# A change to a kernel

A Trainium2 kernel in raw Bass for eight cores. Each change is traced through the code before it is run; then its result is given, and at the end why.

## The inputs

From the reference program:

~~~python
kernel_name = 'mk_adaln_d1_jaxref_1024_45a2c3'
~~~

The reference program's inputs, by name, type and shape, before any split over the cores:

~~~text
L0_attn_X: float32 [8, 2048, 1024]
L0_attn_Wq: float32 [1024, 1024]
L0_attn_Wk: float32 [1024, 1024]
L0_attn_Wv: float32 [1024, 1024]
L0_attn_W_G: float32 [1024, 1024]
L0_attn_W_O: float32 [1024, 1024]
L0_ffn_W1: float32 [1024, 4096]
L0_ffn_b1: float32 [4096]
L0_ffn_quantum_phases: float32 [4096]
L0_ffn_quantum_weights_real: float32 [4096]
L0_ffn_quantum_weights_imag: float32 [4096]
L0_ffn_W2: float32 [4096, 1024]
L0_ffn_b2: float32 [1024]
L0_c: float32 [8, 1024]
L0_wmod: float32 [1024, 6144]
~~~

## The kernel

This version passes the check below. Parts that the changes do not touch are left out, as marked.

~~~python
import numpy as np
import ml_dtypes
from contextlib import ExitStack
import concourse.bass as bass
import concourse.mybir as mybir
from concourse.bass_utils import run_bass_kernel_spmd
F32 = mybir.dt.float32
BF16 = mybir.dt.bfloat16
AF = mybir.ActivationFunctionType
ALU = mybir.AluOpType
AX = mybir.AxisListType
S, D, H, DH = 2048, 1024, 8, 128
DFF = 4096
NT = 4
NHEAD = NT * H
MAGIC = 12582912.0
PI_HI = float(np.float32(3.140625))
PI_LO = float(np.float32(np.pi - 3.140625))
GAMMAS = 1.0 - np.exp2(-5.0 - np.arange(8, dtype=np.float64))
GAMMA_C = [float(g ** 128) for g in GAMMAS]
def host_constants():
    cst = {}
    cst["id_bf"] = np.eye(128, dtype=np.float32).astype(ml_dtypes.bfloat16)
    n = np.arange(128, dtype=np.float64)
    keep = (n[None, :] >= n[:, None])
    cst["keep"] = keep.astype(np.float32)
    cst["cols"] = np.concatenate(
        [np.stack([GAMMAS[h] ** (-n) for h in range(8)], axis=1),
         np.full((128, 1), 1e-5),
         np.stack([1e-6 * 128.0 * GAMMAS[h] ** (-2.0 * n) for h in range(8)], axis=1)],
        axis=1).astype(np.float32)
    return cst
STREAM = [("ca", dk) for dk in range(8)] + [("sa", dk) for dk in range(8)]
N_EARLY = len(STREAM)
STREAM += [("x", 4 + i) for i in range(12)]
N_X = len(STREAM)
STREAM += [("x2", i) for i in range(16)]
ITEM = {key: i for i, key in enumerate(STREAM)}
MODSEG = {"sa": 0, "ca": 1, "ga": 2, "sb": 3, "cb": 4, "gb": 5}
COLUMN = {key: i for i, key in enumerate([(nm, k) for nm in ("ga", "sb", "cb", "gb") for k in range(8)])}
def stream_table():
    slot, nth, behind = [], [], {}
    count, last = [0] * 8, [None] * 8
    for i in range(len(STREAM)):
        s = i % 8 if i < N_EARLY else (i - N_EARLY) % 4 if i < N_X + 8 else (i - N_X) % 2
        slot.append(s)
        nth.append(count[s])
        if last[s] is not None:
            behind[i] = last[s]
        count[s] += 1
        last[s] = i
    return slot, nth, behind
def row_slot_table():
    place = {}
    for k in range(8):
        place[("ga", k)] = k
        place[("wo", k)] = k if k < 4 else k + 4
    for nm in ("sb", "cb"):
        for k in range(8):
            place[(nm, k)] = (0, 1, 8, 9)[k % 4]
    for k in range(8):
        place[("gb", k)] = (2, 3, 0, 1)[k % 4]
    table, count = {}, [0] * 12
    for key, slot in place.items():
        table[key] = (slot, count[slot])
        count[slot] += 1
    return table
WO_ORDER = (4, 5, 0, 1, 2, 3, 6, 7)
def vg_kind(t, j):
    first, second = ("g", "v") if t == 0 else ("v", "g")
    return (first if j < 8 else second), (j % 8) // 4, j % 4
HT_STEP = [[], [], [], [], [], [], [0, 1, 2], [3, 4, 5, 6, 7]]
MOD_STEP = [[], [], [0], [1], [2, 3], [4], [5, 6], [7]]
def bank_table():
    order = [("hT", 0, dk) for dk in range(8)] + [("vg", 0, j) for j in range(16)]
    first = len(order)
    for t in range(NT):
        for j in range(16 if t > 0 else 0):
            order.append(("vg", t, j))
        for s in range(8):
            n = 8 * t + s
            order.append(("q", n))
            order.append(("k", n))
            if t > 0:
                order.append(("wo", t - 1, s))
            if t == 0:
                order += [("hT", 1, dk) for dk in HT_STEP[s]]
    for fk in range(32):
        order.append(("w1", 0, fk))
        if 10 <= fk < 18:
            order.append(("wo", 3, fk - 10))
    wide = order.index(("wo", 3, 7)) + 1
    for t in range(NT):
        if t > 0:
            order += [("w1", t, fk) for fk in range(32)]
        if t == 0:
            order += [("w2", 0, m) for m in range(8)]
        else:
            for m in range(8):
                order.append(("w2", t, m))
    table, count = {}, [0] * 8
    for i, key in enumerate(order):
        b = i % 8 if i < first else (i - first) % 3 if i < wide else (i - wide + 3) % 8
        table[key] = (b, count[b])
        count[b] += 1
    return table, order
def build_program():
    nc = bass.Bass("TRN2", target_bir_lowering=False)
    X_h = nc.dram_tensor("L0_attn_X", [S, D], F32, kind="ExternalInput").ap()
    Wq_h = nc.dram_tensor("Wq_by_head", [D, D], F32, kind="ExternalInput").ap()
    Wk_h = nc.dram_tensor("Wk_by_head", [D, D], F32, kind="ExternalInput").ap()
    Wv_h = nc.dram_tensor("L0_attn_Wv", [D, D], F32, kind="ExternalInput").ap()
    Wg_h = nc.dram_tensor("L0_attn_W_G", [D, D], F32, kind="ExternalInput").ap()
    Wo_h = nc.dram_tensor("L0_attn_W_O", [D, D], F32, kind="ExternalInput").ap()
    W1_h = nc.dram_tensor("L0_ffn_W1", [D, DFF], F32, kind="ExternalInput").ap()
    W2_h = nc.dram_tensor("L0_ffn_W2", [DFF, D], F32, kind="ExternalInput").ap()
    vec_h = nc.dram_tensor("vecs", [128, 128], F32, kind="ExternalInput").ap()
    b2_h = nc.dram_tensor("L0_ffn_b2", [1, D], F32, kind="ExternalInput").ap()
    c_h = nc.dram_tensor("c_row", [1, D], F32, kind="ExternalInput").ap()
    wmT_h = nc.dram_tensor("wmod_T", [6 * D, D], F32, kind="ExternalInput").ap()
    cst_h = {}
    for name, arr in host_constants().items():
        dt = BF16 if arr.dtype == ml_dtypes.bfloat16 else F32
        cst_h[name] = nc.dram_tensor(name, list(arr.shape), dt, kind="ExternalInput").ap()
    x2_h = nc.dram_tensor("x2_scratch", [S, D], F32).ap()
    out_h = nc.dram_tensor("OUT", [S, D], F32, kind="ExternalOutput").ap()
    BASE = 16512
    def at(name, off, shape, dtype=F32):
        return nc.alloc_sbuf_tensor_at(name, shape, dtype, offset=BASE + off)
# ... lines 130 to 134 left out
    wo = at("wo", 65536, [128, 8, 1024], BF16)
# ... lines 136 to 143 left out
    A = 131072
# ... lines 145 to 162 left out
    slots += [at(f"slot{4 + i}", A + 8192 + 4096 * i, [128, 1024]) for i in range(4)]
    rows = [at("row0", 194560, [128, 1024]), at("row1", 202752, [128, 1024]),
            at("row2", 106496, [128, 1024]), at("row3", 110592, [128, 1024])]
    rows += [at(f"row{4 + i}", 65536 + 4096 * i, [128, 1024]) for i in range(4)]
    rows += [at(f"row{8 + i}", 172032 + 4096 * i, [128, 1024]) for i in range(2)]
    rows += [at(f"row{10 + i}", 163840 + 4096 * i, [128, 1024]) for i in range(2)]
    wvf = [at(f"wvf{k}", 65536 + 4096 * k if k < 4 else 98304 + 4096 * (k - 4), [128, 1024])
           for k in range(8)]
    diag = [at("diag0", 77824, [128, 8, 128]), at("diag1", 194560, [128, 8, 128])]
    xres = [at(f"xres{i}", 188416 + 2048 * i, [128, 512]) for i in range(3)]
    quant = at("quant", 188416, [128, 6, 96])
    gb = at("gb", 194560, [128, 1024])
    gbb2 = at("gbb2", 198656, [128, 1024])
    ga = at("ga", 198656, [128, 1024])
    u_b = [at(f"u{i}", 202752 + 1024 * i, [128, 512], BF16) for i in range(2)]
    t_b = [at(f"t{i}", 204800 + 2048 * i, [128, 512]) for i in range(2)]
    C = 208896
    id_bf = at("id_bf_sb", C, [128, 128], BF16)
    ones = at("ones_sb", C + 256, [128, 128])
# ... lines 182 to 203 left out
    gb_c = at("gb_c", C + 2496, [128, 8])
    sgn_c = at("sgn_c", C + 2528, [128, 8])
    dummy = at("dummy", C + 2560, [128, 2])
    b1_c = vecs[:, 0:32]
    hbuf = [hT0, hT1]
    def hT_of(tt):
        return hbuf[tt % 2] if tt < 4 else hT0
    slot_of, nth_of, behind = stream_table()
    row_of = row_slot_table()
    banks, order = bank_table()
    with ExitStack() as ctx:
        def sem(name):
            return ctx.enter_context(nc.semaphore(name))
        psum = [ctx.enter_context(nc.psum_tensor(f"pb{i}", [128, 512], F32)) for i in range(8)]
        s_vecs = sem("s_vecs_loaded")
        s_cols = sem("s_cols_loaded")
        s_keep = sem("s_keep_loaded")
        s_id = sem("s_identity_loaded")
        s_ones = sem("s_ones_written")
        s_b2 = sem("s_b2_loaded")
        s_crow = sem("s_c_row_loaded")
        s_crm = sem("s_c_row_spread_mm")
        s_maskg = sem("s_maskg_built")
        s_x0 = [sem(f"s_x0_{c}_loaded") for c in range(4)]
        s_x0v = sem("s_x0_var_ready")
        s_x0s = sem("s_x0_std_ready")
        s_x0n = sem("s_x0_normalised")
        s_h0 = sem("s_h0_modulated")
        s_ld = [sem(f"s_slot{i}_loaded") for i in range(8)]
        s_cons = sem("s_stream_item_used")
        s_ca1 = sem("s_first_scale_column_ready")
        s_hc = sem("s_h0_scaled")
        s_sab = sem("s_first_shift_spread")
        s_wvf = [sem(f"s_wvf{k}_loaded") for k in range(8)]
        s_vm = sem("s_wv_means_ready")
        s_wvl = sem("s_wv_left_half_centred_dve")
# ... lines 240 to 248 left out
        s_v = sem("s_dve_chain")
# ... lines 250 to 257 left out
        s_bcol = sem("s_second_mod_columns")
        s_wg = [sem(f"s_wg{k}_loaded") for k in range(8)]
        s_wqk = [sem(f"s_wqk_head{h}_loaded") for h in range(8)]
        s_w1 = [sem(f"s_w1q{q}_loaded") for q in range(4)]
        s_w2 = [sem(f"s_w2q{q}_loaded") for q in range(4)]
        s_sc = sem("s_scores_mm")
        s_ktp = sem("s_kT_mm")
        s_mask = sem("s_scores_masked")
        s_ktm = sem("s_kT_copied")
        s_kv = sem("s_kv_mm")
        s_m3 = sem("s_m123_ready")
        s_m4 = sem("s_m4_ready")
        s_mb = sem("s_mb_cast")
        s_mp = sem("s_mp_cast")
        s_av = sem("s_av_mm")
        s_gsq = sem("s_gn_squares")
        s_gstd = sem("s_gn_std")
        s_gated = sem("s_gated_ready")
        s_xl = [sem(f"s_xres{i}_loaded") for i in range(3)]
        s_st = [sem(f"s_xres{i}_stored") for i in range(3)]
        s_l2v = sem("s_ln2_var_ready")
        s_l2s = sem("s_ln2_std_ready")
        s_sin = sem("s_sin_ready")
        s_act = sem("s_act_ready")
        s_outr = sem("s_out_ready")
        s_tr = [sem(f"s_hpre{c}_transposed") for c in range(4)]
        s_gtr = [sem(f"s_gated{i}_transposed") for i in range(3)]
        s_h2 = sem("s_h_modulated_in_place")
        def wait_full(eng, key):
            b, u = banks[key]
            eng.wait_ge(s_full[b], u + 1)
        def wait_copied(eng, key):
            b, u = banks[key]
            eng.wait_ge(s_free[b], u + 1)
        def bank(key):
            return psum[banks[key][0]]
        def sem_full(key):
            return s_full[banks[key][0]]
        def sem_copied(key):
            return s_free[banks[key][0]]
        with nc.Block("blk") as blk:
            @blk.sync
            def _(sync):
                def issue(key):
                    kind, k = key
                    i = ITEM[key]
                    dst = slots[slot_of[i]]
                    if kind in MODSEG:
                        src = wmT_h[MODSEG[kind] * 1024 + k * 128:MODSEG[kind] * 1024 + (k + 1) * 128, :]
                    elif kind == "x":
                        src = X_h[k * 128:(k + 1) * 128, :]
                    else:
                        for e in (2 * k, 2 * k + 1):
                            sync.wait_ge(s_st[e % 3], 16 * (e // 3 + 1))
                        src = x2_h[k * 128:(k + 1) * 128, :]
                    if i in behind:
                        sync.wait_ge(s_cons, behind[i] + 1)
                    sync.dma_start(dst[:, :], src).then_inc(s_ld[slot_of[i]], 16)
                def res_load(n):
                    e = n % 32
                    rows, cs = slice((e // 2) * 128, (e // 2 + 1) * 128), slice((e % 2) * 512, (e % 2 + 1) * 512)
                    if n >= 32:
                        sync.wait_ge(s_st[e % 3], 16 * (e // 3 + 1))
                        src = x2_h[rows, cs]
                    else:
                        src = X_h[rows, cs]
                    sync.dma_start(xres[n % 3][:, :], src).then_inc(s_xl[n % 3], 16)
                def res_store(n):
                    e = n % 32
                    rows, cs = slice((e // 2) * 128, (e // 2 + 1) * 128), slice((e % 2) * 512, (e % 2 + 1) * 512)
                    if n < 32:
                        wait_copied(sync, ("wo", e // 8, e % 8))
                        dst = x2_h[rows, cs]
                    else:
                        sync.wait_ge(s_outr, e + 1)
                        dst = out_h[rows, cs]
                    sync.dma_start(dst, xres[n % 3][:, :]).then_inc(s_st[n % 3], 16)
                    if 3 <= n + 2 < 64:
                        sync.wait_ge(s_st[(n - 1) % 3], 16 * ((n - 1) // 3 + 1))
                        res_load(n + 2)
                def transposed(tt):
                    for c in range(4):
                        last = ("x", 4 * tt + c) if tt < 4 else ("x2", 4 * (tt - 4) + c)
                        sync.wait_ge(s_cons, ITEM[last] + 1)
                        sync.dma_start_transpose(hT_of(tt)[:, :, c * 128:(c + 1) * 128], hpre[:, c, :]
                                                 ).then_inc(s_tr[c], 16)
                def gated_transposed(n):
                    sync.wait_ge(s_gated, n + 1)
                    if n % 8 == 0 and n >= 16:
                        wait_full(sync, ("wo", n // 8 - 2, 7))
                    sync.dma_start_transpose(
                        gT[(n // 8) % 2][:, n % 8, :].rearrange("p (c d) -> p c d", c=4),
                        gated[n % 3][:, :, :].rearrange("p c d -> p (c d)")).then_inc(s_gtr[n % 3], 16)
                def first_x(c):
                    sync.dma_start(x0[c][:, :], X_h[c * 128:(c + 1) * 128, :]).then_inc(s_x0[c], 16)
                for c in range(4):
                    first_x(c)
                for dk in range(8):
                    issue(("ca", dk))
                for dk in range(8):
                    if dk < 4:
                        sync.wait_ge(s_wg[4 + dk], 16)
                    issue(("sa", dk))
                for k in range(8):
                    if k == 4:
                        sync.wait_ge(s_x0n, 4)
                    sync.dma_start(wvf[k][:, :], Wv_h[k * 128:(k + 1) * 128, :]).then_inc(s_wvf[k], 16)
                for c in range(4):
                    sync.wait_ge(s_wqk[c], 32)
                    issue(("x", 4 + c))
                sync.wait_ge(s_qdone, 1)
                for n in range(3):
                    res_load(n)
                for n in range(2):
                    gated_transposed(n)
                for c in range(4):
                    issue(("x", 8 + c))
                for n in range(2, 8):
                    gated_transposed(n)
                wait_full(sync, ("k", 7))
                sync.wait_ge(s_wod, 8)
                transposed(2)
                for g in range(8):
                    if g >= 2:
                        gated_transposed(6 + g)
                    res_store(g)
                    if g % 2 == 0:
                        issue(("x", 12 + g // 2))
                for n in (14, 15):
                    gated_transposed(n)
                wait_full(sync, ("k", 15))
                transposed(3)
                for g in range(8):
# ... lines 391 to 395 left out
                for n in (22, 23):
                    gated_transposed(n)
                wait_full(sync, ("k", 23))
                transposed(4)
                for g in range(8):
# ... lines 401 to 409 left out
                for t in range(NT):
                    if 1 <= t < 3:
                        for c in range(4):
                            issue(("x2", 4 * t + 4 + c))
                    for m in range(8):
                        if t < 3 and m == 0:
                            wait_full(sync, ("w1", t, 31))
                            transposed(5 + t)
                        res_store(32 + 8 * t + m)
                for i in range(3):
                    sync.wait_ge(s_st[i], 16 * len(range(i, 64, 3)))
            @blk.gpsimd
            def _(gpsimd):
                def head_weights(h):
                    for dst, src in ((wq, Wq_h), (wk, Wk_h)):
                        gpsimd.dma_start(dst[:, h, :, :], src[h * 128:(h + 1) * 128, :]
                                         ).then_inc(s_wqk[h], 16)
                def centre_right(k):
                    gpsimd.wait_ge(s_vm, k + 1)
                    gpsimd.tensor_tensor(wv[:, k, 512:1024].rearrange("p (h d) -> p h d", h=4),
                                         wvf[k][:, 512:1024].rearrange("p (h d) -> p h d", h=4),
                                         vmean[:, k, 4:8].unsqueeze(2).to_broadcast([128, 4, 128]),
                                         ALU.add).then_inc(s_wvp, 1)
                def row_load(nm, k):
                    slot, _ = row_of[(nm, k)]
                    if nm in MODSEG:
                        src = wmT_h[MODSEG[nm] * 1024 + k * 128:MODSEG[nm] * 1024 + (k + 1) * 128, :]
                    else:
                        src = Wo_h[k * 128:(k + 1) * 128, :]
                    gpsimd.dma_start(rows[slot][:, :], src).then_inc(s_lr[slot], 16)
                def summed(nm, k):
                    gpsimd.wait_ge(s_col, COLUMN[(nm, k)] + 1)
                def w1_block(q, dk):
                    gpsimd.dma_start(w1[q][:, dk, :],
                                     W1_h[dk * 128:(dk + 1) * 128, q * 1024:(q + 1) * 1024]
                                     ).then_inc(s_w1[q], 16)
                def w2_block(q, f):
                    fk = 8 * q + f
                    gpsimd.dma_start(w2[q][:, f, :], W2_h[fk * 128:(fk + 1) * 128, :]).then_inc(s_w2[q], 16)
# ... lines 449 to 480 left out
                def hpre_free(tt):
                    for c in range(4):
                        gpsimd.wait_ge(s_tr[c], 16 * (tt - 1))
# ... lines 484 to 489 left out
                for k in range(8):
# ... lines 491 to 493 left out
                    row_load("cb", k)
                wait_full(gpsimd, ("wo", 1, 7))
                for k in range(2):
                    row_load("gb", k)
                for k in range(2, 4):
                    summed("cb", k + 2)
                    row_load("gb", k)
                for k in range(4, 8):
                    summed("gb", k - 4)
                    row_load("gb", k)
                for dk in range(8):
                    wait_full(gpsimd, ("vg", 3, 7 + dk))
                    w1_block(0, dk)
                gpsimd.dma_start(gbb2[:, :], b2_h.to_broadcast([128, D])).then_inc(s_b2, 16)
                for h in range(8):
                    wait_full(gpsimd, ("q", 24 + h))
                    w1_block(1, h)
                    w1_block(2, h)
                for h in range(8):
                    wait_full(gpsimd, ("w1", 0, h) if h > 0 else ("k", 31))
                    w1_block(3, h)
                gpsimd.wait_ge(s_gated, 32)
                for f in range(8):
                    wait_full(gpsimd, ("w1", 0, f + 8))
                    w2_block(0, f)
                gpsimd.wait_ge(s_cons, ITEM[("x2", 7)] + 1)
                for f in range(8):
                    wait_full(gpsimd, ("w1", 0, f + 16))
                    w2_block(1, f)
                wait_full(gpsimd, ("wo", 3, 7))
                for f in range(8):
                    wait_full(gpsimd, ("w1", 0, f + 24))
                    w2_block(2, f)
                for f in range(8):
                    w2_block(3, f)
            @blk.tensor
            def _(tensor):
                pos = [0]
                def take(key):
                    assert order[pos[0]] == key, (order[pos[0]], key)
                    pos[0] += 1
                    b, u = banks[key]
                    if u > 0:
                        tensor.wait_ge(s_free[b], u)
                    return psum[b]
                def transposes_h(tt, dk):
                    p = take(("hT", tt, dk))
                    if dk == 0:
                        tensor.wait_ge(s_cons, ITEM[("x", 4 * tt + 3)] + 1)
                    for c in range(4):
                        mm = tensor.matmul(p[:, c * 128:(c + 1) * 128], hpre[:, c, dk * 128:(dk + 1) * 128],
                                           id_bf[:, :], start=True, stop=True)
                    mm.then_inc(sem_full(("hT", tt, dk)), 1)
                def first_transposes():
                    p = [take(("hT", 0, dk)) for dk in range(8)]
                    for c in range(4):
                        tensor.wait_ge(s_x0n, c + 1)
                        for dk in range(8):
                            mm = tensor.matmul(p[dk][:, c * 128:(c + 1) * 128],
                                               hpre[:, c, dk * 128:(dk + 1) * 128],
                                               id_bf[:, :], start=True, stop=True)
                            if c == 3:
                                mm.then_inc(sem_full(("hT", 0, dk)), 1)
# ... lines 557 to 596 left out
                def gate_rows(i):
                    t = 1 if i == 0 else 4
                    tensor.wait_ge(s_diag, i + 1)
                    tensor.wait_ge(s_mask, 8 * t)
                    tensor.wait_ge(s_ktm, 8 * t)
                    for half in range(2):
                        tensor.matmul(psum[3 + half][:, :], ones[:, :], diag[i][:, 4 * half:4 * half + 4, :],
                                      start=True, stop=True).then_inc(s_rowf, 1)
# ... lines 605 to 618 left out
                def proj(name, wt, n):
                    t, h = n // 8, n % 8
                    p = take((name, n))
                    if t == 0:
                        tensor.wait_ge(s_wqk[h], 32)
                    for dk in range(8):
                        mm = tensor.matmul(p[:, :], wt[:, h, dk, :], hT_of(t)[:, dk, :],
                                           start=(dk == 0), stop=(dk == 7))
                    mm.then_inc(sem_full((name, n)), 1)
# ... lines 628 to 681 left out
                def out_proj(t, g):
                    c, half = g // 2, g % 2
                    p = take(("wo", t, g))
                    if g == 0:
                        for i in range(3):
                            tensor.wait_ge(s_gtr[i], 16 * len(range(i, 8 * t + 8, 3)))
                        if t == 0:
                            tensor.wait_ge(s_wod, 8)
                    for h in range(8):
                        mm = tensor.matmul(p[:, :], gT[t % 2][:, h, c * 128:(c + 1) * 128],
                                           wo[:, h, half * 512:(half + 1) * 512],
                                           start=(h == 0), stop=(h == 7))
                    mm.then_inc(sem_full(("wo", t, g)), 1)
                def tail(t, j):
                    n0 = 8 * t
                    if j == 0:
                        skt(n0 + 7)
                    elif j == 1:
                        av(n0 + 6)
                        kv(n0 + 7)
                    elif j == 3:
                        av(n0 + 7)
                def w2_part(p, m, fks, first, last):
                    c, half = m // 2, m % 2
                    for fk in fks:
                        mm = tensor.matmul(p[:, :], act[:, fk, c * 128:(c + 1) * 128],
                                           w2[fk // 8][:, fk % 8, half * 512:(half + 1) * 512],
                                           start=(first and fk == fks[0]), stop=(last and fk == fks[-1]))
                    return mm
# ... lines 711 to 792 left out
            def _(scalar):
                def hT_copy(tt, dk):
                    key = ("hT", tt, dk)
                    wait_full(scalar, key)
                    scalar.activation(hT_of(tt)[:, dk, :], bank(key)[:, :], AF.Identity,
                                      bias=sa_c[:, dk:dk + 1], scale=ca_c[:, dk:dk + 1]
                                      ).then_inc(sem_copied(key), 1)
                def modulate(tt, dk):
                    sc, bi = (ca_c, sa_c) if tt < 4 else (cb_c, sb_c)
                    if dk == 0:
                        for c in range(4):
                            scalar.wait_ge(s_tr[c], 16 * (tt - 1))
                        if tt == 4:
                            scalar.wait_ge(s_bcol, 1)
                    scalar.activation(hT_of(tt)[:, dk, :], hT_of(tt)[:, dk, :], AF.Identity,
                                      bias=bi[:, dk:dk + 1], scale=sc[:, dk:dk + 1]).then_inc(s_h2, 1)
                def first_scale(dk):
                    scalar.wait_ge(s_ca1, dk + 1)
                    wait_copied(scalar, ("hT", 0, dk))
                    scalar.activation(hT1[:, dk, :], hT0[:, dk, :], AF.Copy, scale=ca_c[:, dk:dk + 1]
                                      ).then_inc(s_hc, 1)
                def first_modulate(dk):
                    scalar.wait_ge(s_cons, ITEM[("sa", dk)] + 1)
                    scalar.wait_ge(s_hc, dk + 1)
                    scalar.activation(hT0[:, dk, :], hT0[:, dk, :], AF.Identity,
                                      bias=sa_c[:, dk:dk + 1], scale=ca_c[:, dk:dk + 1]).then_inc(s_h0, 1)
                def centre_left(k):
                    scalar.wait_ge(s_vm, k + 1)
                    for h in range(4):
                        op = scalar.activation(wv[:, k, h * 128:(h + 1) * 128], wvf[k][:, h * 128:(h + 1) * 128],
                                               AF.Identity, bias=vmean[:, k, h:h + 1])
                    op.then_inc(s_wva, 1)
                def gate_copy(i, dst):
                    for half in range(2):
                        scalar.wait_ge(s_rowf, 2 * i + half + 1)
                        scalar.activation(dst[:, half * 512:(half + 1) * 512], psum[3 + half][:, :], AF.Copy
                                          ).then_inc(s_rowc, 1)
                def vg_copy(t, j):
                    w, half, c = vg_kind(t, j)
                    key = ("vg", t, j)
                    if t > 0 and j == 8:
                        scalar.wait_ge(s_gated, 8 * t)
                    wait_full(scalar, key)
                    dst = v_sb if w == "v" else g_sb
                    scalar.activation(dst[:, c, half * 512:(half + 1) * 512], bank(key)[:, :],
                                      AF.Copy if w == "v" else AF.Silu).then_inc(sem_copied(key), 1)
                def k_copy(n):
                    key = ("k", n)
                    wait_full(scalar, key)
                    scalar.activation(kring[n % 2][:, :, :], bank(key)[:, :], AF.Copy
                                      ).then_inc(sem_copied(key), 1)
                def ktm_copy(n):
                    scalar.wait_ge(s_ktp, n + 1)
                    scalar.activation(ktm[n % 2][:, :, :], psum[4][:, :], AF.Copy,
                                      scale=cols[:, n % 8:n % 8 + 1]).then_inc(s_ktm, 1)
                def squares(n):
                    p = psum[6 + n % 2]
                    scalar.wait_ge(s_av, n + 1)
                    for c in range(4):
                        op = scalar.activation(junk[:, c, :], p[:, c * 128:(c + 1) * 128], AF.Square,
                                               accum_out=ss[:, n % 2, c:c + 1])
                    op.then_inc(s_gsq, 1)
                    scalar.wait_ge(s_gsq, n + 1)
                    scalar.activation(gstd[:, n % 2, :], ss[:, n % 2, :], AF.Sqrt,
                                      bias=cols[:, 9 + n % 8:10 + n % 8], scale=1.0 / 128.0
                                      ).then_inc(s_gstd, 1)
                def m4_cast(n):
                    h = n % 8
                    scalar.wait_ge(s_m4, n + 1)
                    scalar.activation(mp[:, h, :], mst[:, h, :], AF.Copy, scale=GAMMA_C[h]
                                      ).then_inc(s_mp, 1)
                def m_cast(n):
                    scalar.wait_ge(s_m3, n + 1)
                    scalar.activation(mb[:, :, :], chain[n % 2][:, :, :], AF.Copy,
                                      scale=GAMMA_C[n % 8]).then_inc(s_mb, 1)
                def ln_std(b):
                    scalar.wait_ge(s_lnv, b)
                    scalar.activation(stdA[:, :], mvA[:, :, 1], AF.Sqrt, bias=cols[:, 8:9]
                                      ).then_inc(s_lns, 1)
                def ln2_std(t):
                    scalar.wait_ge(s_l2v, 4 * (t + 1))
                    scalar.activation(std2[:, 4 * t:4 * t + 4], mv2[:, 4 * t:4 * t + 4, 1], AF.Sqrt,
                                      bias=cols[:, 8:9]).then_inc(s_l2s, 1)
# ... lines 876 to 889 left out
                def tail_behind(t, j):
                    if j == 1:
                        m_cast(8 * t + 7)
# ... lines 893 to 978 left out
            def _(vector):
                chained = [0]
                def after(inst):
                    chained[0] += 1
                    inst.then_inc(s_v, 1)
                    vector.wait_ge(s_v, chained[0])
                def loaded(key):
                    i = ITEM[key]
                    vector.wait_ge(s_ld[slot_of[i]], 16 * (nth_of[i] + 1))
                    return slots[slot_of[i]]
                def quantum_args():
                    x, k, r = [quant[:, i, :] for i in (0, 1, 2)]
                    th, b1 = vecs[:, 32:64], vecs[:, 0:32]
                    vector.tensor_copy(x[:, 0:32], th)
                    vector.tensor_scalar(x[:, 32:64], th, float(np.pi / 2), None, ALU.add)
                    after(vector.scalar_tensor_tensor(x[:, 64:96], b1, 0.1, th, ALU.mult, ALU.add))
                    after(vector.tensor_scalar(k, x, float(1.0 / np.pi), MAGIC, ALU.mult, ALU.add))
                    after(vector.tensor_scalar(k, k, MAGIC, None, ALU.subtract))
                    after(vector.scalar_tensor_tensor(r, k, -PI_HI, x, ALU.mult, ALU.add))
                    after(vector.scalar_tensor_tensor(r, k, -PI_LO, r, ALU.mult, ALU.add))
                    vector.sem_inc(s_qarg, 1)
                def quantum_signs():
                    k, r, p, sg = [quant[:, i, :] for i in (1, 2, 3, 5)]
                    after(vector.tensor_scalar(p, k, 0.5, MAGIC, ALU.mult, ALU.add))
                    after(vector.tensor_scalar(p, p, MAGIC, None, ALU.subtract))
                    after(vector.scalar_tensor_tensor(p, p, -2.0, k, ALU.mult, ALU.add))
                    after(vector.scalar_tensor_tensor(p, p, -2.0, p, ALU.mult, ALU.mult))
                    after(vector.tensor_scalar(sg, p, 1.0, None, ALU.add))
                    vector.tensor_copy(be_c[:, :], r[:, 64:96])
                def quantum_amplitude():
                    sc, sg = quant[:, 4, :], quant[:, 5, :]
                    wr, wi = vecs[:, 64:96], vecs[:, 96:128]
                    vector.wait_ge(s_qsin, 1)
                    after(vector.tensor_mul(sc[:, 0:64], sc[:, 0:64], sg[:, 0:64]))
                    vector.tensor_mul(sc[:, 0:32], sc[:, 0:32], wi)
                    after(vector.tensor_mul(sc[:, 32:64], sc[:, 32:64], wr))
                    after(vector.tensor_add(sc[:, 0:32], sc[:, 0:32], sc[:, 32:64]))
                    after(vector.scalar_tensor_tensor(sc[:, 0:32], sc[:, 0:32], 0.1, wi, ALU.mult, ALU.mult))
                    after(vector.tensor_mul(ap_c[:, :], sc[:, 0:32], sg[:, 64:96]))
                    vector.sem_inc(s_qdone, 1)
                def ln_stats(srcs, part=range(4)):
                    for c in part:
                        x = srcs(c)
                        vector.bn_stats(st6[:, c, 0, :], x[:, 0:512])
                        op = vector.bn_stats(st6[:, c, 1, :], x[:, 512:1024])
                    if 3 not in part:
                        return
                    after(op)
                    for c in range(4):
                        op = vector.bn_aggr(mvA[:, c, :], st6[:, c, :, :])
                    op.then_inc(s_lnv, 1)
                def ln_normalise(b, srcs, used, part=range(4)):
                    if 0 in part:
                        vector.wait_ge(s_lns, b)
                        after(vector.reciprocal(rstdA[:, :], stdA[:, :]))
                        if b <= 2:
                            wait_full(vector, ("hT", b - 1, 7))
                    for c in part:
                        if b == 3:
                            vector.wait_ge(s_tr[c], 16)
                        vector.tensor_scalar(hpre[:, c, :], srcs(c)[:, :], mvA[:, c, 0:1], rstdA[:, c:c + 1],
                                             ALU.subtract, ALU.mult).then_inc(used, 1)
                def ln2_reciprocal(t):
                    vector.wait_ge(s_l2s, t + 1)
                    after(vector.reciprocal(rstd2[:, 4 * t:4 * t + 4], std2[:, 4 * t:4 * t + 4]))
                def ln2_normalise(t, c):
                    i = 4 * t + c
                    vector.wait_ge(s_tr[c], 16 * (t + 2))
                    x = loaded(("x2", i))
                    vector.tensor_scalar(hpre[:, c, :], x[:, :], mv2[:, i, 0:1], rstd2[:, i:i + 1],
                                         ALU.subtract, ALU.mult).then_inc(s_cons, 1)
                def first_stats(c):
                    vector.wait_ge(s_x0[c], 16)
                    vector.bn_stats(st6[:, c, 0, :], x0[c][:, 0:512])
                    after(vector.bn_stats(st6[:, c, 1, :], x0[c][:, 512:1024]))
                    after(vector.bn_aggr(mvA[:, c, :], st6[:, c, :, :]))
                    vector.sem_inc(s_x0v, 1)
                def first_normalise(c):
                    vector.wait_ge(s_x0s, c + 1)
                    after(vector.reciprocal(rstdA[:, c:c + 1], stdA[:, c:c + 1]))
                    vector.tensor_scalar(hpre[:, c, :], x0[c][:, :], mvA[:, c, 0:1], rstdA[:, c:c + 1],
                                         ALU.subtract, ALU.mult).then_inc(s_x0n, 1)
                def first_column(name, dk, dst):
                    x = loaded((name, dk))
                    vector.scalar_tensor_tensor(x[:, :], x[:, :], 1.0, silu_r[:, :], ALU.mult, ALU.mult,
                                                accum_out=dst[:, dk:dk + 1]).then_inc(s_cons, 1)
                    vector.wait_ge(s_cons, ITEM[(name, dk)] + 1)
                def scale_column(dk):
                    first_column("ca", dk, ca_c)
                    vector.tensor_scalar(ca_c[:, dk:dk + 1], ca_c[:, dk:dk + 1], 1.0, None, ALU.add
                                         ).then_inc(s_ca1, 1)
                def shift_column(dk):
                    first_column("sa", dk, sa_c)
                    vector.tensor_copy(sa_b[:, dk, :], sa_c[:, dk:dk + 1].to_broadcast([128, 128])
                                       ).then_inc(s_sab, 1)
                def row_loaded(nm, k):
                    slot, nth = row_of[(nm, k)]
                    vector.wait_ge(s_lr[slot], 16 * (nth + 1))
                    return rows[slot]
                def mod_column(nm, k, dst):
                    x = row_loaded(nm, k)
                    vector.scalar_tensor_tensor(x[:, :], x[:, :], 1.0, silu_r[:, :], ALU.mult, ALU.mult,
                                                accum_out=dst[:, k:k + 1]).then_inc(s_col, 1)
                def clamp_column(nm, col, dg):
                    vector.wait_ge(s_col, COLUMN[(nm, 7)] + 1)
                    after(vector.tensor_scalar(sgn_c[:, :], col[:, :], 0.0, 0.5, ALU.is_ge, ALU.subtract))
                    after(vector.scalar_tensor_tensor(col[:, :], col[:, :], 2.0, sgn_c[:, :], ALU.mult, ALU.mult))
                    after(vector.tensor_scalar(col[:, :], col[:, :], 0.25, 2.0, ALU.max, ALU.mult))
                    after(vector.tensor_mul(col[:, :], sgn_c[:, :], col[:, :]))
                    vector.tensor_mul(dg[:, :, :], id_bf[:, :].unsqueeze(1).to_broadcast([128, 8, 128]),
                                      col[:, :].unsqueeze(2).to_broadcast([128, 8, 128])).then_inc(s_diag, 1)
                def wo_scale(k):
                    x = row_loaded("wo", k)
                    vector.tensor_mul(wo[:, k, :], x[:, :], ga[:, :]).then_inc(s_wod, 1)
                def wv_means(k):
                    mean = vmean[:, k, :]
                    vector.wait_ge(s_wvf[k], 16)
                    after(vector.tensor_reduce(mean, wvf[k][:, :].rearrange("p (h d) -> p h d", h=8),
                                               AX.X, ALU.add))
                    vector.tensor_scalar(mean, mean, -1.0 / 128.0, None, ALU.mult).then_inc(s_vm, 1)
                def centre_left(k):
                    vector.wait_ge(s_vm, k + 1)
                    vector.tensor_add(wv[:, k, 0:512].rearrange("p (h d) -> p h d", h=4),
                                      wvf[k][:, 0:512].rearrange("p (h d) -> p h d", h=4),
                                      vmean[:, k, 0:4].unsqueeze(2).to_broadcast([128, 4, 128])
                                      ).then_inc(s_wvl, 1)
                def first_v_copy(j):
                    key = ("vg", 0, j)
                    _, half, c = vg_kind(0, j)
                    wait_full(vector, key)
                    vector.tensor_copy(v_sb[:, c, half * 512:(half + 1) * 512], bank(key)[:, :]
                                       ).then_inc(sem_copied(key), 1)
                def second_modulate(dk):
                    key = ("hT", 1, dk)
                    wait_full(vector, key)
                    vector.tensor_scalar(hT1[:, dk, :], bank(key)[:, :], ca_c[:, dk:dk + 1], sa_c[:, dk:dk + 1],
                                         ALU.mult, ALU.add).then_inc(sem_copied(key), 1)
                def q_copy(n):
                    key = ("q", n)
                    wait_full(vector, key)
                    vector.tensor_copy(qring[n % 3][:, :, :],
                                       bank(key)[:, :].rearrange("p (c d) -> p c d", c=4)
                                       ).then_inc(sem_copied(key), 1)
                def mask(n):
                    h = n % 8
                    vector.wait_ge(s_sc, n + 1)
                    vector.tensor_mul(abuf[n % 2][:, :, :],
                                      psum[3][:, :].rearrange("p (c d) -> p c d", c=4),
                                      maskg[:, h, :].unsqueeze(1).to_broadcast([128, 4, 128])
                                      ).then_inc(s_mask, 1)
                def states(n):
# ... lines 1130 to 1136 left out
                    for c in range(4 if t < 3 else 3):
                        dst = ch[:, c, :] if c < 3 else mst[:, h, :]
                        kv = psum[5][:, c * 128:(c + 1) * 128]
                        if t == 0 and c == 0:
                            op = vector.tensor_copy(dst, kv)
                        else:
                            src = mst[:, h, :] if c == 0 else ch[:, c - 1, :]
                            op = vector.scalar_tensor_tensor(dst, src, GAMMA_C[h], kv, ALU.mult, ALU.add)
                        if c < 2:
                            after(op)
                        elif c == 2:
                            op.then_inc(s_m3, 1)
                            if t < 3:
# ... lines 1150 to 1158 left out
                    for c in range(4):
                        op = vector.scalar_tensor_tensor(gated[n % 3][:, c, :],
                                                         psum[6 + n % 2][:, c * 128:(c + 1) * 128],
                                                         grs[:, n % 2, c:c + 1],
                                                         g_sb[:, c, h * 128:(h + 1) * 128],
                                                         ALU.mult, ALU.mult)
                    op.then_inc(s_gated, 1)
                def residual(t, g):
                    key, n = ("wo", t, g), 8 * t + g
                    xr = xres[n % 3]
                    wait_full(vector, key)
                    vector.wait_ge(s_xl[n % 3], 16 * (n // 3 + 1))
                    vector.tensor_add(xr[:, :], bank(key)[:, :], xr[:, :]).then_inc(sem_copied(key), 1)
                    wait_copied(vector, key)
                    op = vector.bn_stats(st6w[:, g % 2, :], xr[:, :])
                    if g % 2 == 1:
                        after(op)
                        vector.bn_aggr(mv2[:, 4 * t + g // 2, :], st6w[:, :, :]).then_inc(s_l2v, 1)
                def tail(t, j):
                    n0 = 8 * t
                    if j == 0:
                        mask(n0 + 7)
                        if t >= 1:
                            ln2_reciprocal(t - 1)
                    elif j == 1:
                        states(n0 + 7)
                        gate(n0 + 6)
                    elif j == 3:
                        gate(n0 + 7)
                def from_stream(t):
                    return lambda c: loaded(("x", 4 * t + c))
                def in_slots(t):
                    return lambda c: slots[slot_of[ITEM[("x", 4 * t + c)]]]
                first_stats(0)
                for c in range(1, 4):
# ... lines 1194 to 1215 left out
                for t in range(NT):
# ... lines 1217 to 1248 left out
                    for s in range(8):
# ... lines 1250 to 1268 left out
                        if t == 2 and s % 2 == 1:
                            mod_column("cb", s // 2, cb_c)
                        if t == 3 and s in (1, 3):
                            mod_column("gb", 6 + s // 2, gb_c)
                for t in range(NT):
                    if t == 2:
                        ln2_reciprocal(3)
                    for fk in range(32):
                        key, n = ("w1", t, fk), 32 * t + fk
                        if t == 0:
                            tail(3, fk)
                        tb = t_b[n % 2]
                        if n >= 2:
                            vector.wait_ge(s_act, n - 1)
                        vector.wait_ge(s_sin, n + 1)
                        vector.scalar_tensor_tensor(tb[:, :], u_b[n % 2][:, :], ap_c[:, fk:fk + 1],
                                                    bank(key)[:, :], ALU.mult, ALU.add
                                                    ).then_inc(sem_copied(key), 1)
                        wait_copied(vector, key)
                        vector.tensor_scalar(act[:, fk, :], tb[:, :], b1_c[:, fk:fk + 1], 0.0,
                                             ALU.add, ALU.max).then_inc(s_act, 1)
                        if t == 0 and 10 <= fk < 18:
                            residual(3, fk - 10)
                        if t == 0 and fk == 4:
                            clamp_column("gb", gb_c, diag[1])
                        if t == 0 and 5 <= fk < 9:
                            ln2_normalise(1, fk - 5)
                        if t == 0 and fk == 20:
                            vector.wait_ge(s_b2, 16)
                            vector.wait_ge(s_rowc, 4)
                            vector.tensor_mul(gbb2[:, :], gbb2[:, :], gb[:, :]).then_inc(s_gbb2, 1)
                        if 1 <= t < 3 and fk in (20, 22, 24, 26):
                            ln2_normalise(t + 1, (fk - 20) // 2)
                    for m in range(8):
                        key, e = ("w2", t, m), 8 * t + m
                        n, cs = 32 + e, slice((m % 2) * 512, (m % 2 + 1) * 512)
                        tb, xr = t_b[m % 2], xres[n % 3]
                        if e == 0:
                            vector.wait_ge(s_gbb2, 1)
                        vector.wait_ge(s_xl[n % 3], 16 * (n // 3 + 1))
                        after(vector.tensor_add(xr[:, :], xr[:, :], gbb2[:, cs]))
                        wait_full(vector, key)
                        vector.tensor_mul(tb[:, :], bank(key)[:, :], gb[:, cs]).then_inc(sem_copied(key), 1)
                        wait_copied(vector, key)
                        vector.tensor_add(xr[:, :], xr[:, :], tb[:, :]).then_inc(s_outr, 1)
    return nc
_CACHED = {}
def kernel(**inputs):
    nc = _CACHED.get("nc")
# ... lines 1318 to 1321 left out
    def f32(k):
        return np.ascontiguousarray(np.asarray(inputs[k]))
    def columns(a, n):
        return np.asarray(a).reshape(n, 128).T
    X, Cc = f32("L0_attn_X"), f32("L0_c")
    base = {}
# ... lines 1328 to 1349 left out
~~~

## The check

Each version is built for the chip and then run in the instruction-level simulator with its race detector on. The run must end, and the outputs must be finite and agree with the reference within bounds. A version can fail by a data race, a semaphore race, a deadlock, NaN or inf, wrong values, a read of memory that it has not written, or a refusal by the build. The simulator fills memory that was never written with NaN and refuses most reads of bytes that still belong to an earlier tile.

## Change 1, to the kernel above

~~~diff
--- before.py
+++ after.py
@@ -65,6 +65,9 @@
         table[key] = (slot, count[slot])
         count[slot] += 1
     return table
+def xres_table():
+    place = [n % 5 if n < 32 else (n - 32) % 3 for n in range(64)]
+    return place, [place[:n].count(place[n]) for n in range(64)]
 WO_ORDER = (4, 5, 0, 1, 2, 3, 6, 7)
 def vg_kind(t, j):
     first, second = ("g", "v") if t == 0 else ("v", "g")
@@ -169,7 +172,7 @@
     wvf = [at(f"wvf{k}", 65536 + 4096 * k if k < 4 else 98304 + 4096 * (k - 4), [128, 1024])
            for k in range(8)]
     diag = [at("diag0", 77824, [128, 8, 128]), at("diag1", 194560, [128, 8, 128])]
-    xres = [at(f"xres{i}", 188416 + 2048 * i, [128, 512]) for i in range(3)]
+    xres = [at(f"xres{i}", 188416 + 2048 * i if i < 3 else 192512 + 2048 * i, [128, 512]) for i in range(5)]
     quant = at("quant", 188416, [128, 6, 96])
     gb = at("gb", 194560, [128, 1024])
     gbb2 = at("gbb2", 198656, [128, 1024])
@@ -210,6 +213,7 @@
         return hbuf[tt % 2] if tt < 4 else hT0
     slot_of, nth_of, behind = stream_table()
     row_of = row_slot_table()
+    xr_of, xr_nth = xres_table()
     banks, order = bank_table()
     with ExitStack() as ctx:
         def sem(name):
@@ -273,8 +277,8 @@
         s_gsq = sem("s_gn_squares")
         s_gstd = sem("s_gn_std")
         s_gated = sem("s_gated_ready")
-        s_xl = [sem(f"s_xres{i}_loaded") for i in range(3)]
-        s_st = [sem(f"s_xres{i}_stored") for i in range(3)]
+        s_xl = [sem(f"s_xres{i}_loaded") for i in range(5)]
+        s_st = [sem(f"s_xres{i}_stored") for i in range(5)]
         s_l2v = sem("s_ln2_var_ready")
         s_l2s = sem("s_ln2_std_ready")
         s_sin = sem("s_sin_ready")
@@ -298,6 +302,8 @@
         with nc.Block("blk") as blk:
             @blk.sync
             def _(sync):
+                def stored(n):
+                    sync.wait_ge(s_st[xr_of[n]], 16 * (xr_nth[n] + 1))
                 def issue(key):
                     kind, k = key
                     i = ITEM[key]
@@ -308,7 +314,7 @@
                         src = X_h[k * 128:(k + 1) * 128, :]
                     else:
                         for e in (2 * k, 2 * k + 1):
-                            sync.wait_ge(s_st[e % 3], 16 * (e // 3 + 1))
+                            stored(e)
                         src = x2_h[k * 128:(k + 1) * 128, :]
                     if i in behind:
                         sync.wait_ge(s_cons, behind[i] + 1)
@@ -317,11 +323,11 @@
                     e = n % 32
                     rows, cs = slice((e // 2) * 128, (e // 2 + 1) * 128), slice((e % 2) * 512, (e % 2 + 1) * 512)
                     if n >= 32:
-                        sync.wait_ge(s_st[e % 3], 16 * (e // 3 + 1))
+                        stored(e)
                         src = x2_h[rows, cs]
                     else:
                         src = X_h[rows, cs]
-                    sync.dma_start(xres[n % 3][:, :], src).then_inc(s_xl[n % 3], 16)
+                    sync.dma_start(xres[xr_of[n]][:, :], src).then_inc(s_xl[xr_of[n]], 16)
                 def res_store(n):
                     e = n % 32
                     rows, cs = slice((e // 2) * 128, (e // 2 + 1) * 128), slice((e % 2) * 512, (e % 2 + 1) * 512)
@@ -331,9 +337,18 @@
                     else:
                         sync.wait_ge(s_outr, e + 1)
                         dst = out_h[rows, cs]
-                    sync.dma_start(dst, xres[n % 3][:, :]).then_inc(s_st[n % 3], 16)
-                    if 3 <= n + 2 < 64:
-                        sync.wait_ge(s_st[(n - 1) % 3], 16 * ((n - 1) // 3 + 1))
+                    sync.dma_start(dst, xres[xr_of[n]][:, :]).then_inc(s_st[xr_of[n]], 16)
+                    if 5 <= n + 3 < 32:
+                        stored(n - 2)
+                        res_load(n + 3)
+                    elif n == 31:
+                        for m in (30, 31, 27):
+                            stored(m)
+                        sync.wait_ge(s_l2v, 16)
+                        for m in range(32, 35):
+                            res_load(m)
+                    elif 35 <= n + 2 < 64:
+                        stored(n - 1)
                         res_load(n + 2)
                 def transposed(tt):
                     for c in range(4):
@@ -376,6 +391,8 @@
                     gated_transposed(n)
                 wait_full(sync, ("k", 7))
                 sync.wait_ge(s_wod, 8)
+                for n in (3, 4):
+                    res_load(n)
                 transposed(2)
                 for g in range(8):
                     if g >= 2:
@@ -416,8 +433,8 @@
                             wait_full(sync, ("w1", t, 31))
                             transposed(5 + t)
                         res_store(32 + 8 * t + m)
-                for i in range(3):
-                    sync.wait_ge(s_st[i], 16 * len(range(i, 64, 3)))
+                for n in range(61, 64):
+                    stored(n)
             @blk.gpsimd
             def _(gpsimd):
                 def head_weights(h):
@@ -504,7 +521,6 @@
                 for dk in range(8):
                     wait_full(gpsimd, ("vg", 3, 7 + dk))
                     w1_block(0, dk)
-                gpsimd.dma_start(gbb2[:, :], b2_h.to_broadcast([128, D])).then_inc(s_b2, 16)
                 for h in range(8):
                     wait_full(gpsimd, ("q", 24 + h))
                     w1_block(1, h)
@@ -516,6 +532,10 @@
                 for f in range(8):
                     wait_full(gpsimd, ("w1", 0, f + 8))
                     w2_block(0, f)
+                for n in (28, 29):
+                    gpsimd.wait_ge(s_st[xr_of[n]], 16 * (xr_nth[n] + 1))
+                wait_copied(gpsimd, ("wo", 3, 6))
+                gpsimd.dma_start(gbb2[:, :], b2_h.to_broadcast([128, D])).then_inc(s_b2, 16)
                 gpsimd.wait_ge(s_cons, ITEM[("x2", 7)] + 1)
                 for f in range(8):
                     wait_full(gpsimd, ("w1", 0, f + 16))
@@ -1165,9 +1185,9 @@
                     op.then_inc(s_gated, 1)
                 def residual(t, g):
                     key, n = ("wo", t, g), 8 * t + g
-                    xr = xres[n % 3]
+                    xr = xres[xr_of[n]]
                     wait_full(vector, key)
-                    vector.wait_ge(s_xl[n % 3], 16 * (n // 3 + 1))
+                    vector.wait_ge(s_xl[xr_of[n]], 16 * (xr_nth[n] + 1))
                     vector.tensor_add(xr[:, :], bank(key)[:, :], xr[:, :]).then_inc(sem_copied(key), 1)
                     wait_copied(vector, key)
                     op = vector.bn_stats(st6w[:, g % 2, :], xr[:, :])
@@ -1293,7 +1313,7 @@
                             clamp_column("gb", gb_c, diag[1])
                         if t == 0 and 5 <= fk < 9:
                             ln2_normalise(1, fk - 5)
-                        if t == 0 and fk == 20:
+                        if t == 0 and fk == 27:
                             vector.wait_ge(s_b2, 16)
                             vector.wait_ge(s_rowc, 4)
                             vector.tensor_mul(gbb2[:, :], gbb2[:, :], gb[:, :]).then_inc(s_gbb2, 1)
@@ -1302,10 +1322,10 @@
                     for m in range(8):
                         key, e = ("w2", t, m), 8 * t + m
                         n, cs = 32 + e, slice((m % 2) * 512, (m % 2 + 1) * 512)
-                        tb, xr = t_b[m % 2], xres[n % 3]
+                        tb, xr = t_b[m % 2], xres[xr_of[n]]
                         if e == 0:
                             vector.wait_ge(s_gbb2, 1)
-                        vector.wait_ge(s_xl[n % 3], 16 * (n // 3 + 1))
+                        vector.wait_ge(s_xl[xr_of[n]], 16 * (xr_nth[n] + 1))
                         after(vector.tensor_add(xr[:, :], xr[:, :], gbb2[:, cs]))
                         wait_full(vector, key)
                         vector.tensor_mul(tb[:, :], bank(key)[:, :], gb[:, cs]).then_inc(sem_copied(key), 1)
~~~

### Trace

1. Hunks in order.
- `xres_table()` gives each residual index a slot (`n % 5` below 32, `(n - 32) % 3` after) and its count in that slot.
- `xres` grows to five buffers. Indices 3 and 4 sit at 192512 + 2048·i.
- `xr_of, xr_nth` are built. `s_xl` and `s_st` grow to five each.
- `stored(n)` replaces the `% 3` waits in `issue` and `res_load`.
- `res_store` has a new prefetch rule, with a special branch at n = 31.
- Sync loads 3 and 4 after `s_wod` 8. The final waits become `stored(61..63)`.
- On gpsimd the `gbb2` load moves from after `w1_block(0, …)` to after `w2_block(0, …)`, with three waits.
- Vector: `residual` and the w2 loop use the table, and the `gbb2` multiply moves from fk 20 to fk 27.

2. Addresses. xres0..2 cover 188416 to 194560. xres3 is 192512 + 6144 = 198656 to 200704, and xres4 is 200704 to 202752. `gb` and `diag1` end at 198656, and `row1` and `u0` begin at 202752. The new pair therefore lies exactly on `ga` and `gbb2`, which both occupy 198656 to 202752. Lines 130 to 162 hold other allocations that are not printed, so the check rests on the printed ones. The new buffers need exclusion from `ga` before and from `gbb2` after.

3. Table by hand. Below 32, slot 0 holds 0, 5, …, 30 (seven entries), slot 1 holds 1, …, 31 (seven), slot 2 holds 2, …, 27 (six), slot 3 holds 3, …, 28 (six), and slot 4 holds 4, …, 29 (six). From 32 on only slots 0, 1, 2 appear: 32 has slot 0 and count 7, 33 slot 1 and count 7, 34 slot 2 and count 6. `place[:n].count(place[n])` produces those numbers, so a wait for load 32 is `s_xl[0] >= 128`.

4. Is `ga` still being read when loads 3 and 4 land? Its printed reader is `wo_scale`, `vector.tensor_mul(wo[:, k, :], x[:, :], ga[:, :]).then_inc(s_wod, 1)`, eight times. Sync executes `sync.wait_ge(s_wod, 8)` directly before `res_load(3)` and `res_load(4)`. Each increment is attached to the reading instruction. The scalar copy that fills `ga` precedes those reads. Closed by the `s_wod` wait.

5. Are all loads issued, once each, before they are needed? Loads 0..2 come after `s_qdone`, then 3 and 4. The branch `5 <= n + 3 < 32` fires for n = 2..28 and loads 5..31. At n = 31 loads 32..34 go out. The branch `35 <= n + 2 < 64` fires for n = 33..61 and loads 35..63. For n = 0, 1, 29, 30, 32, 62, 63 nothing is loaded. Every index 0..63 appears once.

6. Does a load overwrite a buffer still in use? At n = 2, load 5 takes slot 0 after `stored(0)`. In the middle, n = 15 loads 18 into slot 3 after `stored(13)`, that is `s_st[3] >= 48`. At n = 28, load 31 takes slot 1 after `stored(26)`. The store is one reader. The other is `bn_stats(…, xr)`, which runs after the add and carries no increment of its own for even g. `res_store(n)` first waits for the copy of residual n, a later vector instruction than `bn_stats` of n − 2. The Trainium skill describes the VectorE queue as strict FIFO, and says the next op ordinarily does not start until the pipe empties. The increment by residual n therefore follows that read.

7. The change of phase at n = 31. Slots 0, 1, 2 last held 30, 31, 27, and `for m in (30, 31, 27): stored(m)` waits for exactly those three. Here no later residual covers `bn_stats` of 31, which raises the question of an uncovered read. `sync.wait_ge(s_l2v, 16)` closes it. `s_l2v` rises once per odd g, 4 per t, 16 in all, and the sixteenth is `bn_aggr` in `residual(3, 7)` after `after(op)` on that `bn_stats`.

8. In the output phase, load 35 at n = 33 takes slot 0 after `stored(32)`, and load 63 at n = 61 takes slot 1 after `stored(60)`. The store waits on `s_outr`, the last vector write of that buffer. No `bn_stats` exists there. The end waits `stored(61)`, `(62)`, `(63)` fall on slots 2, 0, 1, the last store in each. Slots 3 and 4 end at 28 and 29, waited for by gpsimd.

9. `x2_h` reads. `res_load(32 + e)` and `issue(("x2", k))` wait `stored(e)`. For e = 23 that is slot 3, count 4, `s_st[3] >= 80`. Could two stores on one semaphore be in flight and satisfy a wait together? Store n + 5 follows load n + 5, which waited for store n. Across the boundary, store 32 follows load 32, which waited `stored(30)`, and the same holds for 33 over 31 and 34 over 27. Loads on one `s_xl` are separated by the same chain. At most one DMA per semaphore is outstanding, as the Trainium skill's DMA page demands (one semaphore per in-flight slot).

10. The `gbb2` load over xres3 and xres4. Gpsimd waits `s_st[3] >= 96` and `s_st[4] >= 96`, the sixth and last store of each. The vector reads by `bn_stats` of 28 and 29 precede the add of `residual(3, 6)`, and `wait_copied(gpsimd, ("wo", 3, 6))` waits for that add. `bn_stats` of 29 is additionally completed by `after(op)`. Earlier readers are behind the load chain, including `ga`'s through `s_wod`. No later residual index uses slots 3 or 4.

11. Can the moved load stall anything forever? The vector reaches fk 27 and waits `s_b2`. Gpsimd needs `s_gated` 32, w1 banks 8..15 full, `w2_block(0, …)`, stores 28 and 29 (copied at fk 14 and 15), and the copy at fk 16. All precede fk 27 and none needs `s_b2`. The following `s_cons` wait on x2 item 7 is met at fk 8.

12. Does the new `s_l2v` wait on sync close a cycle? `residual(3, 7)` runs at fk 17 and needs load 31, issued at `res_store(28)`, before sync stops there. The vector does not need anything from sync's later items before fk 17 in the printed lines: `ln2_normalise(1, …)` at fk 5..8 reads x2 items 4..7, and their loads must lie in lines 401 to 409. Those loads depend on stores 8..15, long finished. The exact order in the left-out lines is not decided here, but the change does not edit them.

13. Reads of `gbb2`: the multiply at fk 27 waits `s_b2` 16 and `s_rowc` 4 and then raises `s_gbb2`. The first w2 use comes after fk 31 and waits `s_gbb2` 1. The DMA writes all [128, 1024] floats before the read. Four extra semaphores are added against the 256 on the core, of which some are reserved, and the printed list stays below that.

14. Weighing. Neither counts, slot order nor moved waits show a fault. The riskiest new access is the gpsimd DMA into `gbb2` over the last residuals in xres3 and xres4, closed by the waits on stores 28 and 29 together with `wait_copied(gpsimd, ("wo", 3, 6))`. Next is load 33 over `bn_stats` of 31, closed by `s_l2v` 16. The remaining doubt is an unprinted buffer at 198656 or an unprinted use of the old `% 3` indexing. The forecast is a pass.

Verdict before the run: it passes the check (chance of passing: 88 in 100).

### Result

The version passed the check. It also gave the right result on a Trainium2 chip.

## Why change 1 passed

A near version failed with a data race:

~~~text
RaceCondition: Single-core race (core 0)
WRITE(xres1_121) without proper synchronization with prior op READ(xres1_121) which is DVE instruction #670, but this WRITE is only synchronized with DVE instructions through #669. The current op is SDMA packets on HWDGE queue of SP (qSPDynamicHW) engines 0,1,2,3,4,5,6,7,8,9,10,11,12,13,14,15 (#157 on engine 0).
Prior Instruction I-8418 : DVE BNStats out=[dt.float32@st6w_149_set+6:[[12, 128], [1, 6]]] in=[dt.float32@xres1_121_set:[[512, 128], [1, 512]]]  update:S[s_dve_chain]++1
[cut]
~~~

From that version to this one:

~~~diff
--- before.py
+++ after.py
@@ -345,4 +345,5 @@
                         for m in (30, 31, 27):
                             stored(m)
+                        sync.wait_ge(s_l2v, 16)
                         for m in range(32, 35):
                             res_load(m)
~~~

The weakest place is the change of slot pattern at n = 31. `xr_of` puts residual 31 and load 33 both in slot 1, so `res_load(33)` rewrites the buffer that `residual(3, 7)` has just used.

In that branch `stored(31)` covers only the store. The store waits for `wait_copied(sync, ("wo", e // 8, e % 8))`, which is raised by `tensor_add`, not by the later `vector.bn_stats(st6w[:, g % 2, :], xr[:, :])`. Elsewhere the residual load follows a store whose add comes after the earlier buffer's `bn_stats`; after residual 31 no such add exists.

`sync.wait_ge(s_l2v, 16)` supplies the order. `s_l2v` rises once per odd g, four per t, and its sixteenth increment is on the `bn_aggr` of `residual(3, 7)`, after `after(op)` has waited for that `bn_stats`.

The near version differs by this line alone. Its message names a write to xres1 unordered against DVE #670, a BNStats updating `s_dve_chain`, synchronized only through #669. The update of `s_dve_chain` marks an odd g, and of slot 1's odd residuals 1, 11, 21 and 31 only 31 is reloaded with no later residual's add before the load, so the pair is load 33 and the `bn_stats` of 31. The deciding rule comes from code and message: a load must be ordered after the last reader, not only after the add that its store waited on.

The chip result was reported separately as right. The near version on a chip: not run.

The trace in hindsight. The forecast was right. Step 7 decided it: it asked whether `bn_stats` of 31 is uncovered and closed that with the sixteenth `s_l2v` increment, which is the pair the near version's message shows. Step 14 ranked it second, behind the `gbb2` load. Step 12 rested on left-out lines for the loads of x2 items 4 to 7, step 2 on unprinted allocations, and step 4 on unprinted calls that fill `ga` and run `wo_scale`. The pass settles, for the check, the doubts about an unprinted buffer at 198656 and an unprinted use of the old `% 3` indexing.

To carry over. When a buffer rotation changes its pattern, list at the boundary every reader of each slot's last occupant and check that the next load is ordered after the final one, not only after the store or an increment raised before that read.
